# A change to a kernel

A Trainium2 kernel in raw Bass. Each change is traced through the code before it is run; then its result is given, and at the end why.

## The kernel

This version passes the check below. Parts that the changes do not touch are left out, as marked.

~~~python
import numpy as np
import concourse.bass as bass
from concourse import mybir
from collections import namedtuple
from contextlib import ExitStack
F32 = mybir.dt.float32
BF16 = mybir.dt.bfloat16
I32 = mybir.dt.int32
ALU = mybir.AluOpType
ACT = mybir.ActivationFunctionType
AX = mybir.AxisListType.X
P = 128
D = 192
# ... lines 14 to 16 left out
S = 256
W = 64
T = S // P
FF = 768
FC = FF // P
FS = 384
FSC = FS // P
E = 16
NST = 2
# ... lines 26 to 29 left out
XROW = SIG0 + E
NEG_BAND = -1.0e30
NEG_KEY = -1.0e30
M_FLOOR = -4.0e9
SCALE = 0.25
ST = (0, 1)
BAND_COLS = [(0, 0, 192), (192, 64, 192)]
CAUSAL_Q = [(0, 0, 128), (128, 0, 256)]
CAUSAL_K = [(0, 0, 256), (256, 128, 128)]
SCOLS = 384
# ... lines 40 to 42 left out
TOK_BACK_LINKS = 6
MASK_LINKS = 1
# ... lines 45 to 50 stand in the diff
Turn = namedtuple("Turn", "s it pair wqk wv wb wf")
PROD = (6, 10, 13)
LEAD = 2
def constants():
    def cols(ranges, fn):
        m = np.zeros((P, SCOLS), np.float32)
        for t, (c, f0, w) in enumerate(ranges):
# ... lines 58 to 68 left out
    far = cols(BAND_COLS, lambda a, b: np.where((np.abs(a // W - b // W) <= 1) & (np.abs(a - b) > W), -NEG_BAND, 0.0))
# ... lines 70 to 84 left out
    before = same & (r[:, None] < r[None, :])
# ... lines 86 to 96 left out
def wait_apart(eng, sem, value, held, held_value):
    eng.lower_val(value)
    eng.wait_ge(held, held_value)
    eng.wait_ge(sem, value)
class Semaphores:
    def __init__(self, nc):
        self.nc, self.all = nc, []
    def __call__(self, name):
        self.all.append(self.nc.alloc_semaphore(name))
        return self.all[-1]
    def lift(self, sems):
        for s in sems:
            self.nc.sync.sem_inc(s, 1)
        self.nc.all_engine_barrier()
    def close(self):
        self.nc.clear_and_free_semaphores(self.all)
        self.nc.all_engine_barrier()
        self.all = []
class Phase:
    def __init__(self, sems, counts, tag, lifted):
        self.n, self.lifted = counts, lifted
        self.sem = {k: [sems(f"{tag}_{k}{s}") for s in ST] for k in counts}
        sems.lift([x for k in lifted for x in self.sem[k]])
    def value(self, key, it, k=None):
        n = self.n[key]
        return it * n + ((n if k is None else k) + (key in self.lifted))
    def wait(self, eng, key, s, it, k=None):
        assert k != 0 or key in self.lifted, key
        eng.wait_ge(self.sem[key][s], self.value(key, it, k))
    def wait_apart(self, eng, key, s, it, k, held, held_value):
        wait_apart(eng, self.sem[key][s], self.value(key, it, k), held, held_value)
    def inc(self, ins, key, s):
        ins.then_inc(self.sem[key][s], 16 if key in ("h_in", "am_in", "h_st", "x_st", "y_st", "s_st", "xp", "mr", "mT", "r_in") else 1)
def build(nc, a, out, B, L, V):
    ctx = ExitStack()
    with ctx:
        N = B * S
        NT = N // P
        PAIRS = B // NST
        NIT = L * PAIRS
        CAP = N // E * 2
        hbuf = nc.dram_tensor("hbuf", [(L + 1) * N + NST * S, D], F32, kind="Internal").ap()
        xs = nc.dram_tensor("xs", [N, XROW], F32, kind="Internal").ap()
# ... lines 140 to 274 stand in the diff
    NIT = L * PAIRS
    with ExitStack() as ctx:
        sb = lambda name, shape, dt: ctx.enter_context(nc.sbuf_tensor(name, shape, dt))
        sbs = lambda name, shape, dt: [sb(f"{name}{s}", shape, dt) for s in ST]
        sem = Semaphores(nc)
        banks = [ctx.enter_context(nc.psum_tensor(f"banks{s}", [P, 4, 512], F32)) for s in ST]
# ... lines 281 to 291 left out
        eye = sb("eye", [P, P], F32)
        eyeb = sb("eyeb", [P, P], BF16)
        maskf = sb("maskf", [P, 4, SCOLS], F32)
        maskb = sb("maskb", [P, 4, SCOLS], BF16)
        far = sb("far", [P, SCOLS + T], F32)
        rope = sb("rope", [P, T, 3, DH], F32)
        kb_i = sb("kb_i", [P, NT], I32)
        kb = sb("kb", [P, NT + T], F32)
        amc = sb("amc", [P, NT], F32)
        live = sb("live", [P, NT + T], F32)
        amp = sb("amp", [P, NT], F32)
        half = sb("half", [P, T], F32)
        hcur = sbs("hcur", [P, T, D], F32)
# ... lines 305 to 328 left out
        hout = sbs("hout", [P, T, D], F32)
        stt = sbs("stt", [P, T, 6], F32)
        mv = sbs("mv", [P, T, 2], F32)
        ve = sbs("ve", [P, T], F32)
# ... lines 333 to 338 stand in the diff
        sig = sbs("sig", [P, T, E], F32)
# ... lines 340 to 345 stand in the diff
            aT_ps=1, aT=1, wo_ps=1, var1=1, rstd1=1, h1=1, h1T_ps=1, h1T=1)
        ctx.callback(sem.close)
        layer_sems = Semaphores(nc)
        tok = Phase(layer_sems, dict(
# ... lines 350 to 355 stand in the diff
            for c in range(2):
                for t in range(T):
                    last = nc.tensor.transpose(dst[0:DC, c * S + t * P:c * S + (t + 1) * P],
                                               src[:, t, c * DC:(c + 1) * DC], eye[:])
            return last
        def pe_hidden_T(ph, pe, G, F, causal):
# ... lines 362 to 364 left out
            ph.wait(pe, "x0" if causal else "h_in", s, G.it)
# ... lines 366 to 429 left out
        def pe_products(ph, pe, K, g, kcols):
# ... lines 431 to 437 left out
            at = (g % 2) * S
# ... lines 439 to 478 left out
        def up_cols(ph, f):
            at = f * P if ph is tok else (f % 2) * FS + (f // 2) * P
# ... lines 481 to 701 left out
        class Chain:
            def __init__(self, ph, dve, turn, key):
                self.ph, self.dve, self.key, self.s, self.k = ph, dve, key, turn.s, 0
                self.base = turn.it * ph.n[key]
            def link(self, fn):
                if self.k:
                    self.wait()
                self.inc(fn())
            def inc(self, ins):
                self.k += 1
                ins.then_inc(self.ph.sem[self.key][self.s], 1)
            def wait(self):
                self.dve.wait_ge(self.ph.sem[self.key][self.s], self.base + self.k)
            def wait_apart(self, held, held_value):
                wait_apart(self.dve, self.ph.sem[self.key][self.s], self.base + self.k, held, held_value)
            def end(self):
                assert self.k == self.ph.n[self.key], (self.key, self.k)
# ... lines 719 to 798 left out
        def dve_row_max(ph, dve, F, p, qcols):
            s = F.s
            ph.wait(dve, "sc1", s, F.it, 2 * p + 2)
            src, at = banks[s][:, 2 * (p % 2):2 * (p % 2) + 2, :], slice(2 * p, 2 * p + 2)
# ... lines 803 to 838 left out
        def input_norm_begin(ph, dve, turn):
            ch = Chain(ph, dve, turn, "nl")
            ph.wait(dve, "h_in", turn.s, turn.it)
            norm_stats(ch, hcur[turn.s])
            norm_mean(ch)
            norm_var(ch, "var0", 1e-5)
# ... lines 845 to 851 stand in the diff
                dve_sums(ph, dve, bc, K, amp[:, bass.ds(K.pair * (NST * T) + s * T, T)])
                dve_divide(ph, dve, bc, K, True)
            if F:
# ... lines 855 to 860 stand in the diff
                bc.inc(nc.vector.tensor_tensor(flat_tok(h1[s]), bank[s][1][:, 0:2 * D], flat_tok(resid[s]), ALU.add))
                bc.wait()
# ... lines 863 to 868 left out
                bc.end()
            if G:
                ph.wait(dve, "qk", G.s, G.it)
                second = Chain(ph, dve, G, "sl")
# ... lines 873 to 878 stand in the diff
                ph.wait(dve, "w2_ps", b, B.it)
                ph.wait(dve, "hb2", b, B.it)
                ph.wait(dve, "h_st", b, B.it, 0)
                ph.inc(nc.vector.tensor_tensor(flat_tok(hout[b]), bank[1 - b][0][:, 0:2 * D], flat_tok(resid2[b]), ALU.add),
# ... lines 883 to 967 left out
        def pool_rstd(ph, pool, turn, var, done):
            s = turn.s
            ph.wait(pool, var, s, turn.it)
            ph.inc(nc.gpsimd.tensor_tensor(rstd[s][:], ve[s][:], half[:], ALU.pow), done, s)
        def pool_masks(ph, pool, F):
            s = F.s
            mc = Chain(ph, pool, F, "ml")
            ph.wait(pool, "am_in", s, F.it)
            ph.wait(pool, "h1", s, F.it, 0)
            mc.inc(nc.gpsimd.tensor_tensor(amb[s][:], far[:, 0:SCOLS], amb[s][:], ALU.mult))
# ... lines 978 to 986 stand in the diff
                pool.wait_ge(w_back, K.wb)
# ... lines 988 to 993 stand in the diff
            if F:
                input_rstd(ph, pool, F.s, F.it + 1)
            if K:
                pool_rstd(ph, pool, K, "var1", "rstd1")
        def sp_maxima(ph, sp, F, held, held_value):
# ... lines 999 to 1002 left out
            ph.wait_apart(sp, "mr", s, F.it, None, held, held_value)
            sp.wait_ge(held, held_value)
# ... lines 1005 to 1025 stand in the diff
                    turn(0, it, n, l))
            half_of(tok, eng, new(1, it + 2, 0), new(0, it + 2, 0), turn(1, it + 1, n + 1, l), turn(0, it + 1, n + 1, l),
                    turn(1, it, n, l))
            half_of(tok, eng, new(0, it + 3, 1), new(1, it + 2, 0), new(0, it + 2, 0), turn(1, it + 1, n + 1, l),
# ... lines 1030 to 1032 left out
        def causal_layer(eng, half_of, ph):
# ... lines 1034 to 1038 left out
            with eng.Fori(0, PAIRS - 2) as i:
                half_of(ph, eng, seq(0, i + 2), seq(1, i + 1), seq(0, i + 1), seq(1, i), seq(0, i))
                half_of(ph, eng, seq(1, i + 2), seq(0, i + 2), seq(1, i + 1), seq(0, i + 1), seq(1, i))
            n = PAIRS - 1
            half_of(ph, eng, None, seq(1, n), seq(0, n), seq(1, n - 1), seq(0, n - 1))
# ... lines 1044 to 1066 stand in the diff
                nc.vector.memset(stack[s][:, :, 1, :, DC + 1:DC + 3], -1.0).then_inc(c_ok, 1)
            nc.vector.memset(ve[0][:], 1.0).then_inc(c_ok, 1)
            nc.vector.memset(ve[1][:], 1.0).then_inc(c_ok, 1)
            for s in ST:
                nc.vector.memset(hTa[s][DC:DC + 1], 1.0)
# ... lines 1072 to 1097 stand in the diff
                    tok.wait_apart(sp, "h1", s, F.it, 0, c_in, 112)
                    rows = hbuf[bass.ds(F.it * (NST * S) + s * S, S), :]
                    tok.inc(sp.dma_start(resid[s][:], rows.rearrange("(t p) d -> p t d", p=P)), "r_in", s)
                def transposes(V, K):
# ... lines 1102 to 1104 left out
                    tok.wait_apart(sp, "stk", s, V.it, None, c_in, 112)
                    if K:
                        tok.wait(sp, "sc2", K.s, K.it)
                    sp.wait_ge(c_in, 112)
# ... lines 1109 to 1111 left out
                def load_masks(F):
                    tok.wait_apart(sp, "ms", F.s, F.it, None, c_in, 112)
                    load_am(F.pair + 1, F.s)
                def store(B):
                    s = B.s
                    tok.wait_apart(sp, "h2", s, B.it, None, c_in, 112)
                    rows = hbuf[bass.ds((B.it + PAIRS) * (NST * S) + s * S, S), :]
                    tok.inc(sp.dma_start(rows.rearrange("(t p) d -> p t d", p=P), hout[s][:]), "h_st", s)
                def load_qk(l):
                    sp.dma_start(wqk[:], a["wqkv"][bass.ds(l, 1), :, :, 0:2 * D].rearrange("o p c n -> (o p) c n")).then_inc(w_qk, 16)
                def load_v(l):
                    sp.dma_start(wv[:], a["wqkv"][bass.ds(l, 1), :, :, 2 * D:3 * D].rearrange("o p c n -> (o p) c n")).then_inc(w_v, 16)
                def load_back(l):
                    sp.dma_start(wo[:], a["wo"][bass.ds(l, 1)].rearrange("o p c n -> (o p) c n")).then_inc(w_back, 16)
                    sp.dma_start(vec[:], a["vec"][bass.ds(l, 1), 4 * D:7 * D].to_broadcast([P, 3 * D])).then_inc(w_back, 16)
                def load_ffn(l):
                    for dst, key in ((w1, "w1"), (w2, "w2")):
# ... lines 1129 to 1155 stand in the diff
                        tok.wait_apart(sp, "qk", 1, it + 1, None, c_in, 112)
                        load_qk(l + 1)
                    def next_v():
                        tok.wait_apart(sp, "v", 1, it + 1, None, c_in, 112)
                        load_v(l + 1)
# ... lines 1161 to 1168 stand in the diff
                    half(new(1, it + 2, 0), new(0, it + 2, 0), turn(1, it + 1, -1, l), turn(0, it + 1, n + 1, l),
                         turn(1, it, n, l))
                    half(new(0, it + 3, 1), new(1, it + 2, 0), new(0, it + 2, 0), turn(1, it + 1, n + 1, l),
                         turn(0, it + 1, n + 1, l), next_back)
                    half(new(1, it + 3, 1), new(0, it + 3, 1), new(1, it + 2, 0), new(0, it + 2, 0),
# ... lines 1174 to 1190 stand in the diff
                sp.wait_ge(w_v, 16 * (L + 1))
# ... lines 1192 to 1197 stand in the diff
                    sp.wait_ge(tok.sem["am_in"][s], 16 * (NIT + 1))
                    sp.wait_ge(tok.sem["xp"][s], 32 * NIT + 1)
                    sp.wait_ge(tok.sem["mr"][s], 16 * NIT)
                    sp.wait_ge(tok.sem["mT"][s], 16 * NIT)
# ... lines 1202 to 1217 stand in the diff
                token_layers(pe, tensor_token)
        layer_sems.close()
        car = Phase(sem, dict(
# ... lines 1221 to 1225 left out
        with nc.Block() as block:
            @block.sync
            def _(sp):
                sp.dma_start(gw[:], a["gw"]).then_inc(c_in, 16)
                def load_h(i, s):
                    rows = hbuf[bass.ds(i * (NST * S) + (L * N + s * S), S), :]
                    car.inc(sp.dma_start(hcur[s][:], rows.rearrange("(t p) d -> p t d", p=P)), "h_in", s)
                def sync_half(ph, sp, G, V, F, K, B):
                    if F:
# ... lines 1235 to 1237 left out
                        ph.wait_apart(sp, "h1", s, F.it, 0, c_in, 16 * 8)
                        rows = hbuf[bass.ds(F.it * (NST * S) + (L * N + s * S), S), :]
                        ph.inc(sp.dma_start(resid[s][:], rows.rearrange("(t p) d -> p t d", p=P)), "r_in", s)
                    if V:
# ... lines 1242 to 1244 left out
                        ph.wait_apart(sp, "stk", s, V.it, None, c_in, 16 * 8)
                        if K:
                            ph.wait(sp, "sc2", K.s, K.it)
                        sp.wait_ge(c_in, 16 * 8)
# ... lines 1249 to 1253 left out
                    if B:
                        s = B.s
                        rows = bass.ds(B.it * (NST * S) + s * S, S)
                        ph.wait(sp, "sig", s, B.it)
                        ph.inc(sp.dma_start(xs[rows, :].rearrange("(t p) d -> p t d", p=P), xr[s][:]), "x_st", s)
                        ph.wait_apart(sp, "sT", s, B.it, None, c_in, 16 * 8)
# ... lines 1260 to 1265 left out
                for s in ST:
                    for key, n in (("h_in", PAIRS + 1), ("x_st", PAIRS), ("s_st", PAIRS), ("y_st", PAIRS), ("xp", 2 * PAIRS),
                                   ("mr", PAIRS), ("mT", PAIRS), ("r_in", PAIRS)):
                        sp.wait_ge(car.sem[key][s], 16 * n + (key in car.lifted))
            @block.gpsimd
            def _(pool):
                for s in ST:
                    input_rstd(car, pool, s, 0)
                causal_layer(pool, pool_causal, car)
            @block.scalar
            def _(act):
                act.wait_ge(c_in, 16 * 8)
                causal_layer(act, scalar_causal, car)
            @block.vector
            def _(dve):
                dve.wait_ge(c_in, 16 * 8)
                for s in ST:
                    input_norm_begin(car, dve, Turn(s, 0, 0, None, None, None, None))
                    input_norm_end(car, dve, Turn(s, 0, 0, None, None, None, None))
                causal_layer(dve, vector_causal, car)
            @block.tensor
            def _(pe):
                pe.wait_ge(c_in, 16 * 8)
                causal_layer(pe, tensor_causal, car)
def route(nc, a, xs, sd, ids_d, out, N, CAP):
# ... lines 1291 to 1294 left out
    G = CAP // P
# ... lines 1296 to 1299 left out
    with ExitStack() as ctx:
        sem = Semaphores(nc)
# ... lines 1302 to 1304 left out
        before = sel("before", [P, P], F32)
# ... lines 1306 to 1331 left out
        sb = lambda name, shape, dt: ctx.enter_context(nc.sbuf_tensor("exp_" + name, shape, dt))
        eye = sb("eye_x", [P, P], F32)
# ... lines 1334 to 1360 left out
        chain, blk_in, blk_out, hl_ok, tr_ok, hlT_ok = (sem("s_chain"), sem("s_bin"), sem("s_bout"),
# ... lines 1362 to 1366 left out
        block = ctx.enter_context(nc.Block())
        @block.sync
        def _(sp):
# ... lines 1370 to 1399 left out
        def _(pool):
            def gather(i, u):
                wait_apart(pool, i_in[u], i * 16 + 16, eye_in, 16)
                for g in range(G):
                    pool.indirect_dma_start(xg[u][:, g, :], None, xs,
                                            bass.IndirectOffsetOnAxis(ap=idx[u][:, g:g + 1], axis=0)
                                            ).then_inc(g_in[u], 16)
            def scatter(i, u):
                if not (isinstance(i, int) and i * 2 + u == 0):
                    pool.wait_ge(y_st, (i * 2 + u) * (16 * G))
                for g in range(G):
                    if g % 2 == 0:
                        wait_apart(pool, y_ok, (i * 2 + u) * NX + (g // 2 + 2), eye_in, 16)
                    pool.indirect_dma_start(y_out, bass.IndirectOffsetOnAxis(ap=idx[u][:, g:g + 1], axis=0),
                                            yb[u][:, g, :], None, compute_op=ALU.add).then_inc(y_st, 16)
            pool.wait_ge(eye_in, 16)
            gather(0, 0)
            gather(0, 1)
            for u in U:
                scatter(0, u)
                gather(1, u)
            with pool.Fori(1, E // 2 - 1) as i:
                for u in U:
                    scatter(i, u)
                    gather(i + 1, u)
            for u in U:
                scatter(E // 2 - 1, u)
        @block.scalar
        def _(act):
            def read_xT(e):
                for k in range(1, NX, 2):
                    act.wait_ge(xT_ps, e * NX + k + 1)
                    nc.scalar.copy(xT[:, :, k * 2 * P:(k + 1) * 2 * P], ps_x[k % 2][:].rearrange("p (c n) -> p c n", c=2)
                                   ).then_inc(xT_s, 1)
            def gates(e):
                for k in range(NF):
                    act.wait_ge(g_ps, e * NF + k + 1)
                    act.wait_ge(hid_ok, e * NF + max(k, 1))
                    nc.scalar.activation(sg[k % 2][:], ps_g[k % 2][:], ACT.Silu).then_inc(sg_ok, 1)
            read_xT(0)
            with act.Fori(0, E // 2 - 1) as i:
                for u in U:
                    gates(i * 2 + u)
                    read_xT(i * 2 + (u + 1))
            gates(E - 2)
            read_xT(E - 1)
            gates(E - 1)
        @block.vector
        def _(dve):
# ... lines 1449 to 1468 left out
            def link(ins):
                n[0] += 1
                ins.then_inc(chain, 1)
                dve.wait_ge(chain, n[0])
# ... lines 1473 to 1583 left out
        def _(pe):
# ... lines 1585 to 1622 left out
            def gate_up(i, u):
# ... lines 1624 to 1627 left out
                def piece(n, c, top, start, stop):
# ... lines 1629 to 1635 left out
                    rows = slice(0, D64) if top else slice(D64, P)
# ... lines 1637 to 1654 left out
            def ids(j, u):
# ... lines 1656 to 1701 left out
def kernel(**inputs):
# ... lines 1703 to 1705 left out
    tok = {k[len("L0_tok_"):]: v for k, v in g.items() if k.startswith("L0_tok_")}
    B = g["x"].shape[0]
    L = tok["Wq"].shape[0]
    V = tok["emb_word"].shape[0]
# ... lines 1710 to 1744 left out
~~~

## The check

Each version is built for the chip and then run in the instruction-level simulator with its race detector on. The run must end, and the outputs must be finite and agree with the reference within bounds. A version can fail by a data race, a semaphore race, a deadlock, NaN or inf, wrong values, a read of memory that it has not written, or a refusal by the build. The simulator fills memory that was never written with NaN and refuses most reads of bytes that still belong to an earlier tile. The race detector takes semaphore waits and drains, with what follows from them, as order. Queue order serves between TensorE's matmuls and transposes, except in the row-tile case below; on another engine it does not order a compute instruction's write after an earlier compute instruction's read, whatever the distance. It also counts as data races, when nothing orders them, two engines on one PSUM bank and 32-partition quadrant, reads included; two matmuls from different row tiles of one tiling mode into one bank and quadrant; and two Pool instructions in which different Q7 cores both read or both write the same 16 partitions, the cores being counted from each operand's start partition. A wait on an engine's compute instruction covers its earlier compute instructions. Most reads of SBUF or PSUM bytes last written under another tensor's name are refused, padding included.

## Change 1, to the kernel above

~~~diff
--- before.py
+++ after.py
@@ -45,6 +45,9 @@
 FFN_LINKS = 3
 CAUSAL_BACK_LINKS = 5
 SCORE_LINKS = 1
+EMBED_LINKS = 4
+FIRST_LINKS = 15
+EMBED_AHEAD = 2
 NPAIR = 3
 UP_BEGIN = (0, 1, 2)
 UP_REST = (3, 4, 5)
@@ -140,135 +143,9 @@
         sd = nc.dram_tensor("sd", [E, N], F32, kind="Internal").ap()
         am_d = nc.dram_tensor("am_d", [B + NST, SCOLS], F32, kind="Internal").ap()
         ids_d = nc.dram_tensor("ids_d", [E, CAP], I32, kind="Internal").ap()
-        embed(nc, a, hbuf, am_d, B, V, (L + 1) * N)
-        tower(nc, a, hbuf, am_d, xs, sd, out, B, L)
+        tower(nc, a, hbuf, am_d, xs, sd, out, B, L, V)
         route(nc, a, xs, sd, ids_d, out, N, CAP)
-def embed(nc, a, hbuf, am_d, B, V, HROWS):
-    N = B * S
-    NT = N // P
-    G = 4
-    STEPS = NT // G
-    PAST = 2
-    MASK_LINKS = 15
-    with ExitStack() as ctx:
-        sb = lambda name, shape, dt: ctx.enter_context(nc.sbuf_tensor("emb_" + name, shape, dt))
-        sem = Semaphores(nc)
-        ids_raw = sb("ids_raw", [P, NT], I32)
-        idf = sb("idf", [P, NT], F32)
-        neg = sb("neg", [P, NT], F32)
-        ids = sb("ids", [P, NT], I32)
-        emb = sb("emb", [P, NT, D], F32)
-        pos = sb("pos", [P, T, D], F32)
-        lnw = sb("lnw", [P, 2 * D], F32)
-        st = [sb(f"st{u}", [P, G, 6], F32) for u in range(2)]
-        mv = [sb(f"mv{u}", [P, G, 2], F32) for u in range(2)]
-        ve = [sb(f"ve{u}", [P, G], F32) for u in range(2)]
-        half = sb("half", [P, G], F32)
-        rstd = [sb(f"rstd{u}", [P, G], F32) for u in range(2)]
-        z = [sb(f"z{u}", [P, G, D], F32) for u in range(2)]
-        mi = sb("mi", [B, S], I32)
-        PADW = S + 2 * W
-        mw = [sb("mw0", [B, PADW], F32), sb("mw1", [B, PADW], F32)]
-        in_sem, row_sem, mask_sem, am_st = sem("e_in"), sem("e_row"), sem("e_mask"), sem("e_amst")
-        ids_ok, gathered = sem("e_ids"), [sem(f"e_gath{g}") for g in range(STEPS)]
-        chain, var_ok, rstd_ok, z_ok, z_out, const_ok = (sem("e_chain"), sem("e_var"), sem("e_rstd"), sem("e_z"),
-                                                         [sem(f"e_zout{u}") for u in range(2)], sem("e_const"))
-        ctx.callback(sem.close)
-        block = ctx.enter_context(nc.Block())
-        @block.sync
-        def _(sp):
-            sp.dma_start(ids_raw[:], a["x"].rearrange("b (t p) -> p (b t)", p=P), allow_slow_non_contiguous=True).then_inc(in_sem, 16)
-            sp.dma_start(pos[:], a["emb_pos"].rearrange("(t p) d -> p t d", p=P)).then_inc(row_sem, 16)
-            sp.dma_start(lnw[:], a["emb_ln"].to_broadcast([P, 2 * D])).then_inc(row_sem, 16)
-            sp.dma_start(mi[:], a["mask"]).then_inc(mask_sem, 16)
-            sp.wait_ge(chain, MASK_LINKS)
-            for c, f0, w in BAND_COLS:
-                sp.dma_start(am_d[0:B, c:c + w], mw[0][:, f0:f0 + w]).then_inc(am_st, 16)
-                sp.dma_start(am_d[B:B + NST, c:c + w], mw[0][0:NST, f0:f0 + w]).then_inc(am_st, 16)
-            for g in range(STEPS):
-                sp.wait_ge(z_ok, g + 1)
-                rows = hbuf[g * G * P:(g + 1) * G * P, :]
-                sp.dma_start(rows.rearrange("(t p) d -> p t d", p=P), z[g % 2][:]).then_inc(z_out[g % 2], 16)
-                if g == 0:
-                    rows = hbuf[HROWS:HROWS + G * P, :]
-                    sp.dma_start(rows.rearrange("(t p) d -> p t d", p=P), z[0][:]).then_inc(z_out[0], 16)
-            for u in range(2):
-                sp.wait_ge(z_out[u], 16 * (STEPS // 2 + (u == 0)))
-            sp.wait_ge(am_st, 64)
-        @block.gpsimd
-        def _(pool):
-            nc.gpsimd.memset(half[:], -0.5).then_inc(const_ok, 1)
-            pool.wait_ge(ids_ok, 1)
-            for g in range(STEPS + PAST):
-                if g < STEPS:
-                    for t in range(g * G, (g + 1) * G):
-                        pool.indirect_dma_start(emb[:, t, :], None, a["emb_word"],
-                                                bass.IndirectOffsetOnAxis(ap=ids[:, t:t + 1], axis=0)
-                                                ).then_inc(gathered[g], 16)
-                if g == PAST:
-                    pool.wait_ge(const_ok, 1)
-                if g >= PAST:
-                    u = (g - PAST) % 2
-                    pool.wait_ge(var_ok, g - PAST + 1)
-                    nc.gpsimd.tensor_tensor(rstd[u][:], ve[u][:], half[:], ALU.pow).then_inc(rstd_ok, 1)
-        @block.vector
-        def _(dve):
-            n = [0]
-            def link(ins):
-                n[0] += 1
-                ins.then_inc(chain, 1)
-                dve.wait_ge(chain, n[0])
-            dve.wait_ge(in_sem, 16)
-            link(nc.vector.tensor_copy(idf[:], ids_raw[:]))
-            link(nc.vector.tensor_scalar(neg[:], idf[:], 0.0, float(V), ALU.is_lt, ALU.mult))
-            link(nc.vector.tensor_tensor(idf[:], idf[:], neg[:], ALU.add))
-            link(nc.vector.tensor_scalar(idf[:], idf[:], 0.0, float(V - 1), ALU.max, ALU.min))
-            nc.vector.tensor_copy(ids[:], idf[:]).then_inc(ids_ok, 1)
-            link(nc.vector.memset(mw[0][:], 0.0))
-            dve.wait_ge(mask_sem, 16)
-            link(nc.vector.tensor_scalar(mw[0][:, W:W + S], mi[:], 0, None, ALU.is_gt))
-            src = 0
-            for sh in (1, 2, 4, 8, 16, 32, 64):
-                width = PADW - sh
-                nc.vector.tensor_copy(mw[1 - src][:, width:PADW], mw[src][:, width:PADW])
-                link(nc.vector.tensor_tensor(mw[1 - src][:, 0:width], mw[src][:, 0:width],
-                                             mw[src][:, sh:sh + width], ALU.max))
-                src = 1 - src
-            link(nc.vector.tensor_tensor(mw[0][:, 0:S], mw[1][:, 0:S], mw[1][:, 1:S + 1], ALU.max))
-            link(nc.vector.tensor_scalar(mw[0][:, 0:S], mw[0][:, 0:S], -1.0, 1.0, ALU.mult, ALU.add))
-            assert n[0] == MASK_LINKS, n
-            dve.wait_ge(row_sem, 32)
-            def moments(g):
-                u, e = g % 2, emb[:, g * G:(g + 1) * G, :]
-                e4 = e.rearrange("p (c t) d -> p c t d", t=T)
-                dve.wait_ge(gathered[g], 16 * G)
-                link(nc.vector.tensor_tensor(e4, e4, pos[:].unsqueeze(1).to_broadcast([P, G // T, T, D]), ALU.add))
-                for t in range(G):
-                    last = nc.vector.bn_stats(st[u][:, t, :], e[:, t, :])
-                link(last)
-                for t in range(G):
-                    last = nc.vector.bn_aggr(mv[u][:, t, :], st[u][:, t, :])
-                link(last)
-                nc.vector.tensor_scalar(ve[u][:], mv[u][:, :, 1], 1e-12, None, ALU.add).then_inc(var_ok, 1)
-            def normalise(g):
-                u, e = g % 2, emb[:, g * G:(g + 1) * G, :]
-                for t in range(G):
-                    last = nc.vector.scalar_tensor_tensor(e[:, t, :], e[:, t, :], mv[u][:, t, 0:1], lnw[:, 0:D],
-                                                          ALU.subtract, ALU.mult)
-                link(last)
-                dve.wait_ge(rstd_ok, g + 1)
-                if g >= 2:
-                    dve.wait_ge(z_out[u], 16 * (g // 2 + (u == 0)))
-                for t in range(G):
-                    last = nc.vector.scalar_tensor_tensor(z[u][:, t, :], e[:, t, :], rstd[u][:, t:t + 1], lnw[:, D:2 * D],
-                                                          ALU.mult, ALU.add)
-                last.then_inc(z_ok, 1)
-            moments(0)
-            for g in range(STEPS):
-                if g + 1 < STEPS:
-                    moments(g + 1)
-                normalise(g)
-def tower(nc, a, hbuf, am_d, xs, sd, out, B, L):
+def tower(nc, a, hbuf, am_d, xs, sd, out, B, L, V):
     N = B * S
     NT = N // P
     PAIRS = B // NST
@@ -333,6 +210,21 @@
         rstd = sbs("rstd", [P, T], F32)
         shift = sbs("shift", [P, T], F32)
         zero = sb("zero", [P, 1], F32)
+        ids_raw = sb("ids_raw", [P, NT], I32)
+        idf = sb("idf", [P, NT], F32)
+        neg = sb("neg", [P, NT], F32)
+        ids = sb("ids", [P, NT + T], I32)
+        pos = sb("pos", [P, T, D], F32)
+        lnw = sb("lnw", [P, 2 * D], F32)
+        est = sbs("est", [P, T, 6], F32)
+        emv = sbs("emv", [P, T, 2], F32)
+        eve = sbs("eve", [P, T], F32)
+        erstd = sbs("erstd", [P, T], F32)
+        ring = sbs("ring", [P, T, D], F32)
+        now = sbs("now", [P, T], I32)
+        PADW = S + 2 * W
+        mi = sb("mi", [B, S], I32)
+        mw = [sb("mw0", [B, PADW], F32), sb("mw1", [B, PADW], F32)]
         spare = sbs("spare", [P, 2], F32)
         gw = sb("gw", [P, 2, E], F32)
         xr = sbs("xr", [P, T, XROW], F32)
@@ -340,6 +232,10 @@
         sT = sbs("sT", [E, S], F32)
         w_qk, w_v, w_back, w_ffn = sem("w_qk"), sem("w_v"), sem("w_back"), sem("w_ffn")
         c_in, c_ok, kb_ok, half_ok = sem("c_in"), sem("c_ok"), sem("kb_ok"), sem("half_ok")
+        ids_in, row_in, mask_in, am_st, ids_ok, first = (sem("ids_in"), sem("row_in"), sem("mask_in"), sem("am_st"), sem("ids_ok"),
+                                                         sem("first"))
+        first_in, gathered, z_ok, z_out, now_ok = [[sem(f"{key}{s}") for s in ST] for key in (
+            "first_in", "gathered", "z_ok", "z_out", "now_ok")]
         common = dict(
             h_in=16, r_in=16, hT_ps=1, hT=1, qk_ps=2, v_ps=1, qk=2, v=1, stk=1, xp=32,
             qh=2, sc1=NH, mx=NH // 2, m=1, mr=16, mT=16, sc2=NH, p=NH, pv=NH, ot=1, otT_ps=2, att=1,
@@ -350,6 +246,7 @@
             common, tb=2, am_in=16, ms=1, ml=MASK_LINKS, hb2=1, w1_ps=FC, g=FC, w2_ps=1, r2=1, var2=1, rstd2=1, h2=1,
             h_st=16, sl=TOK_STACK_LINKS, fl=MAX_LINKS, bl=TOK_BACK_LINKS, b2=FFN_LINKS), "t",
             ("h1", "h1T", "r2", "h_st", "xp", "tb"))
+        em = Phase(layer_sems, dict(el=EMBED_LINKS, var=1, rstd=1), "e", ())
         flat_tok = lambda x: x[:].rearrange("p t d -> p (t d)")
         flat_pT = lambda s: pT[s][:].rearrange("p a b -> p (a b)")
         def pe_transposes(src, dst):
@@ -845,7 +742,42 @@
             ch.end()
         def input_norm_end(ph, dve, turn):
             norm_scale(Chain(ph, dve, turn, "nl"), turn.it, hcur[turn.s], h1[turn.s], "rstd0", "x0")
-        def vector_token(ph, dve, G, V, F, K, B):
+        def embed_rows(X):
+            return (hcur if isinstance(X.it, int) and X.it == 0 else ring)[X.s]
+        def embed_moments(dve, X):
+            s, x, ch = X.s, embed_rows(X), Chain(em, dve, X, "el")
+            dve.wait_ge(*((first_in[s], 16 * T) if x is hcur[s] else (gathered[s], X.it * (16 * T))))
+            ch.inc(nc.vector.tensor_tensor(x[:], x[:], pos[:], ALU.add))
+            ch.wait()
+            for t in range(T):
+                last = nc.vector.bn_stats(est[s][:, t, :], x[:, t, :])
+            ch.inc(last)
+            ch.wait_apart(row_in, 32)
+            for t in range(T):
+                last = nc.vector.bn_aggr(emv[s][:, t, :], est[s][:, t, :])
+            ch.inc(last)
+            ch.wait()
+            em.inc(nc.vector.tensor_scalar(eve[s][:], emv[s][:, :, 1], 1e-12, None, ALU.add), "var", s)
+            return ch
+        def embed_normalise(dve, X, ch):
+            s, x = X.s, embed_rows(X)
+            for t in range(T):
+                last = nc.vector.scalar_tensor_tensor(x[:, t, :], x[:, t, :], emv[s][:, t, 0:1], lnw[:, 0:D],
+                                                      ALU.subtract, ALU.mult)
+            ch.inc(last)
+            em.wait(dve, "rstd", s, X.it)
+            ch.wait()
+            for t in range(T):
+                last = nc.vector.scalar_tensor_tensor(x[:, t, :], x[:, t, :], erstd[s][:, t:t + 1], lnw[:, D:2 * D],
+                                                      ALU.mult, ALU.add)
+            ch.end()
+            if x is hcur[s]:
+                last.then_inc(tok.sem["h_in"][s], 16)
+            else:
+                last.then_inc(z_ok[s], 1)
+        def vector_token(ph, dve, G, V, F, K, B, X=None):
+            if X and K:
+                ec = embed_moments(dve, X)
             if K:
                 s = K.s
                 bc = Chain(ph, dve, K, "bl")
@@ -855,6 +787,8 @@
                 dve_maxima(ph, dve, Chain(ph, dve, F, "fl"), F)
             if G:
                 dve_rest(ph, dve, G)
+            if X and K:
+                embed_normalise(dve, X, ec)
             if K:
                 ph.wait(dve, "wo_ps", s, K.it)
                 ph.wait(dve, "r_in", s, K.it)
@@ -873,6 +807,8 @@
                 dve_second(ph, dve, second, G)
                 second.end()
                 dve_stack(ph, dve, G, bass.ds(G.pair * (NST * T) + G.s * T, T))
+            if X and not K:
+                embed_normalise(dve, X, embed_moments(dve, X))
             if B:
                 b = B.s
                 fc = Chain(ph, dve, B, "b2")
@@ -978,9 +914,26 @@
             mc.wait()
             ph.inc(nc.gpsimd.tensor_tensor(mseq[s][:], maskf[:, 1, :], amb[s][:], ALU.add), "ms", s)
             mc.end()
-        def pool_token(ph, pool, G, V, F, K, B):
+        def pool_gather(pool, X):
+            s = X.s
+            early = isinstance(X.it, int) and X.it < EMBED_AHEAD
+            at = ids[:, X.it * (NST * T) + s * T:(X.it + 1) * (NST * T)] if early else now[s]
+            if not early:
+                pool.wait_ge(z_out[s], X.it * 16 + 16)
+                nc.gpsimd.tensor_copy(now[s][:], ids[:, bass.ds(X.it * (NST * T) + s * T, T)]).then_inc(now_ok[s], 1)
+                wait_apart(pool, now_ok[s], X.it - 1, ids_ok, 1)
+            for t in range(T):
+                pool.indirect_dma_start(embed_rows(X)[:, t, :], None, a["emb_word"],
+                                        bass.IndirectOffsetOnAxis(ap=at[:, t:t + 1], axis=0)
+                                        ).then_inc((first_in if embed_rows(X) is hcur[s] else gathered)[s], 16)
+        def pool_embed_rstd(pool, X):
+            em.wait(pool, "var", X.s, X.it)
+            em.inc(nc.gpsimd.tensor_tensor(erstd[X.s][:], eve[X.s][:], half[:], ALU.pow), "rstd", X.s)
+        def pool_token(ph, pool, G, V, F, K, B, X=None):
             if F:
                 pool_masks(ph, pool, F)
+            if X:
+                pool_embed_rstd(pool, X)
             if K:
                 s = K.s
                 pool_rstd(ph, pool, K, "var1", "rstd1")
@@ -988,6 +941,8 @@
                 ph.wait(pool, "h1", s, K.it)
                 ph.inc(nc.gpsimd.tensor_tensor(resid2[s][:], h1[s][:], B2.unsqueeze(1).to_broadcast([P, T, D]), ALU.add),
                        "hb2", s)
+            if X:
+                pool_gather(pool, embed_turn(1 - X.s, X.it + X.s))
             if B:
                 pool_rstd(ph, pool, B, "var2", "rstd2")
         def pool_causal(ph, pool, G, V, F, K, B):
@@ -1005,21 +960,34 @@
             ph.inc(sp.dma_start(qkT[s][DC + 1:DC + 3, 0:NH, :], mrT[s][0:2 * NH].rearrange("p t c -> p (t c)")), "mT", s)
         def turn(s, it, pair, layer):
             return Turn(s, it, pair, (layer + 1) * 16, (layer + 1) * 16, (layer + 1) * 32, (layer + 1) * 64)
-        def token_layers(eng, half_of):
-            half_of(tok, eng, turn(0, 0, 0, 0), None, None, None, None)
-            half_of(tok, eng, turn(1, 0, 0, 0), turn(0, 0, 0, 0), None, None, None)
-            half_of(tok, eng, turn(0, 1, 1, 0), turn(1, 0, 0, 0), turn(0, 0, 0, 0), None, None)
-            half_of(tok, eng, turn(1, 1, 1, 0), turn(0, 1, 1, 0), turn(1, 0, 0, 0), turn(0, 0, 0, 0), None)
-            with eng.Fori(0, L - 1) as l:
+        def embed_turn(s, it):
+            return Turn(s, it, None, None, None, None, None)
+        def token_layers(eng, half_of, embeds=False):
+            X = lambda s, it: (embed_turn(s, it + EMBED_AHEAD),) if embeds else ()
+            half_of(tok, eng, turn(0, 0, 0, 0), None, None, None, None, *X(0, 0))
+            half_of(tok, eng, turn(1, 0, 0, 0), turn(0, 0, 0, 0), None, None, None, *X(1, 0))
+            half_of(tok, eng, turn(0, 1, 1, 0), turn(1, 0, 0, 0), turn(0, 0, 0, 0), None, None, *X(0, 1))
+            half_of(tok, eng, turn(1, 1, 1, 0), turn(0, 1, 1, 0), turn(1, 0, 0, 0), turn(0, 0, 0, 0), None, *X(1, 1))
+            if embeds:
+                with eng.Fori(0, PAIRS - 2 - EMBED_AHEAD) as i:
+                    two_halves(eng, half_of, 0, i, X)
+                with eng.Fori(PAIRS - 2 - EMBED_AHEAD, PAIRS - 2) as i:
+                    two_halves(eng, half_of, 0, i)
+                layer_end(eng, half_of, 0, False)
+            with eng.Fori(1 if embeds else 0, L - 1) as l:
                 token_layer(eng, half_of, l, False)
             token_layer(eng, half_of, L - 1, True)
+        def two_halves(eng, half_of, l, i, X=lambda s, it: ()):
+            it = l * PAIRS + i
+            half_of(tok, eng, turn(0, it + 2, i + 2, l), turn(1, it + 1, i + 1, l), turn(0, it + 1, i + 1, l),
+                    turn(1, it, i, l), turn(0, it, i, l), *X(0, it + 2))
+            half_of(tok, eng, turn(1, it + 2, i + 2, l), turn(0, it + 2, i + 2, l), turn(1, it + 1, i + 1, l),
+                    turn(0, it + 1, i + 1, l), turn(1, it, i, l), *X(1, it + 2))
         def token_layer(eng, half_of, l, last):
             with eng.Fori(0, PAIRS - 2) as i:
-                it = l * PAIRS + i
-                half_of(tok, eng, turn(0, it + 2, i + 2, l), turn(1, it + 1, i + 1, l), turn(0, it + 1, i + 1, l),
-                        turn(1, it, i, l), turn(0, it, i, l))
-                half_of(tok, eng, turn(1, it + 2, i + 2, l), turn(0, it + 2, i + 2, l), turn(1, it + 1, i + 1, l),
-                        turn(0, it + 1, i + 1, l), turn(1, it, i, l))
+                two_halves(eng, half_of, l, i)
+            layer_end(eng, half_of, l, last)
+        def layer_end(eng, half_of, l, last):
             n, it = PAIRS - 2, l * PAIRS + (PAIRS - 2)
             new = lambda s, it, pair: None if last else turn(s, it, pair, l + 1)
             half_of(tok, eng, new(0, it + 2, 0), turn(1, it + 1, n + 1, l), turn(0, it + 1, n + 1, l), turn(1, it, n, l),
@@ -1044,23 +1012,37 @@
             half_of(ph, eng, None, None, seq(1, n), seq(0, n), seq(1, n - 1))
             half_of(ph, eng, None, None, None, seq(1, n), seq(0, n))
             half_of(ph, eng, None, None, None, None, seq(1, n))
-        def setup_dve(dve):
-            dve.wait_ge(c_in, 16 * 7)
-            nc.vector.tensor_copy(eyeb[:], eye[:]).then_inc(c_ok, 1)
-            nc.vector.tensor_copy(maskb[:], maskf[:]).then_inc(c_ok, 1)
-            nc.vector.memset(kb[:, NT:], 0.0).then_inc(c_ok, 1)
-            nc.vector.tensor_scalar(kb[:, 0:NT], kb_i[:], 0, -NEG_KEY, ALU.is_gt, ALU.mult).then_inc(kb_ok, 1)
-            nc.vector.memset(live[:, NT:], 1.0)
-            nc.vector.tensor_scalar(live[:, 0:NT], amc[:], -1.0, 1.0, ALU.mult, ALU.add)
-            nc.vector.tensor_tensor(amp[:].rearrange("p (b t) -> p b t", t=T), amc[:].rearrange("p (b t) -> p b t", t=T),
-                                    far[:, SCOLS:].unsqueeze(1).to_broadcast([P, NT // T, T]), ALU.mult)
-            dve.wait_ge(kb_ok, 1)
-            nc.vector.tensor_scalar(kb[:, 0:NT], kb[:, 0:NT], NEG_KEY, None, ALU.add).then_inc(c_ok, 1)
+        def first_dve(dve):
+            n = [0]
+            def link(ins):
+                n[0] += 1
+                ins.then_inc(first, 1)
+                dve.wait_ge(first, n[0])
+            dve.wait_ge(ids_in, 16)
+            nc.vector.memset(ids[:, NT:], 0)
+            link(nc.vector.tensor_copy(idf[:], ids_raw[:]))
+            link(nc.vector.tensor_scalar(neg[:], idf[:], 0.0, float(V), ALU.is_lt, ALU.mult))
+            link(nc.vector.tensor_tensor(idf[:], idf[:], neg[:], ALU.add))
+            link(nc.vector.tensor_scalar(idf[:], idf[:], 0.0, float(V - 1), ALU.max, ALU.min))
+            nc.vector.tensor_copy(ids[:, 0:NT], idf[:]).then_inc(ids_ok, 1)
+            link(nc.vector.memset(mw[0][:], 0.0))
+            dve.wait_ge(mask_in, 16)
+            link(nc.vector.tensor_scalar(mw[0][:, W:W + S], mi[:], 0, None, ALU.is_gt))
+            src = 0
+            for sh in (1, 2, 4, 8, 16, 32, 64):
+                width = PADW - sh
+                nc.vector.tensor_copy(mw[1 - src][:, width:PADW], mw[src][:, width:PADW])
+                link(nc.vector.tensor_tensor(mw[1 - src][:, 0:width], mw[src][:, 0:width],
+                                             mw[src][:, sh:sh + width], ALU.max))
+                src = 1 - src
+            link(nc.vector.tensor_tensor(mw[0][:, 0:S], mw[1][:, 0:S], mw[1][:, 1:S + 1], ALU.max))
+            link(nc.vector.tensor_scalar(mw[0][:, 0:S], mw[0][:, 0:S], -1.0, 1.0, ALU.mult, ALU.add))
+            assert n[0] == FIRST_LINKS, n
             for s in ST:
                 nc.vector.memset(vaug[s][:], 0.0)
                 nc.vector.memset(mrow[s][:], 0.0)
                 nc.vector.memset(stack[s][:, :, :, :, DC:], 0.0).then_inc(kb_ok, 1)
-            dve.wait_ge(kb_ok, 3)
+            dve.wait_ge(kb_ok, 2)
             for s in ST:
                 nc.vector.memset(vaug[s][:, :, :, DH:DH + 1], 1.0)
                 nc.vector.memset(stack[s][:, :, 0, :, DC:DC + 1], 1.0)
@@ -1072,26 +1054,61 @@
                 nc.vector.memset(hT[s][DC:DC + 1], 1.0)
             nc.vector.memset(zero[:], 0.0)
             nc.vector.memset(rstd[0][:], 1.0).then_inc(c_ok, 1)
+            dve.wait_ge(row_in, 32)
+        def setup_dve(dve):
+            dve.wait_ge(c_in, 16 * 7)
+            nc.vector.tensor_copy(eyeb[:], eye[:]).then_inc(c_ok, 1)
+            nc.vector.tensor_copy(maskb[:], maskf[:]).then_inc(c_ok, 1)
+            nc.vector.memset(kb[:, NT:], 0.0).then_inc(c_ok, 1)
+            nc.vector.tensor_scalar(kb[:, 0:NT], kb_i[:], 0, -NEG_KEY, ALU.is_gt, ALU.mult).then_inc(kb_ok, 1)
+            nc.vector.memset(live[:, NT:], 1.0)
+            nc.vector.tensor_scalar(live[:, 0:NT], amc[:], -1.0, 1.0, ALU.mult, ALU.add)
+            nc.vector.tensor_tensor(amp[:].rearrange("p (b t) -> p b t", t=T), amc[:].rearrange("p (b t) -> p b t", t=T),
+                                    far[:, SCOLS:].unsqueeze(1).to_broadcast([P, NT // T, T]), ALU.mult)
+            dve.wait_ge(kb_ok, 3)
+            nc.vector.tensor_scalar(kb[:, 0:NT], kb[:, 0:NT], NEG_KEY, None, ALU.add).then_inc(c_ok, 1)
             dve.wait_ge(c_ok, 9)
         with nc.Block() as block:
             @block.sync
             def _(sp):
+                sp.dma_start(ids_raw[:], a["x"].rearrange("b (t p) -> p (b t)", p=P), allow_slow_non_contiguous=True).then_inc(ids_in, 16)
+                sp.dma_start(mi[:], a["mask"]).then_inc(mask_in, 16)
+                sp.dma_start(pos[:], a["emb_pos"].rearrange("(t p) d -> p t d", p=P)).then_inc(row_in, 16)
+                sp.dma_start(lnw[:], a["emb_ln"].to_broadcast([P, 2 * D])).then_inc(row_in, 16)
                 sp.dma_start(eye[:], a["c_eye"]).then_inc(c_in, 16)
                 sp.dma_start(maskf[:], a["c_masks"].rearrange("m p c -> p m c")).then_inc(c_in, 16)
                 sp.dma_start(far[:], a["c_far"]).then_inc(c_in, 16)
                 sp.dma_start(rope[:], a["c_rope"]).then_inc(c_in, 16)
                 sp.dma_start(kb_i[:], a["mask"].rearrange("b (t p) -> p (b t)", p=P), allow_slow_non_contiguous=True).then_inc(c_in, 16)
-                for t in range(T):
-                    c = BAND_COLS[t][0] + t * P - BAND_COLS[t][1]
-                    sp.dma_start(amc[:].rearrange("p (b t) -> p b t", t=T)[:, :, t], am_d[0:B, c:c + P].rearrange("b p -> p b"),
-                                 allow_slow_non_contiguous=True).then_inc(c_in, 16)
+                def set_up():
+                    sp.wait_ge(first, FIRST_LINKS)
+                    for c, f0, w in BAND_COLS:
+                        sp.dma_start(am_d[0:B, c:c + w], mw[0][:, f0:f0 + w]).then_inc(am_st, 16)
+                        sp.dma_start(am_d[B:B + NST, c:c + w], mw[0][0:NST, f0:f0 + w]).then_inc(am_st, 16)
+                    sp.wait_ge(am_st, 64)
+                    for t in range(T):
+                        c = BAND_COLS[t][0] + t * P - BAND_COLS[t][1]
+                        sp.dma_start(amc[:].rearrange("p (b t) -> p b t", t=T)[:, :, t], am_d[0:B, c:c + P].rearrange("b p -> p b"),
+                                     allow_slow_non_contiguous=True).then_inc(c_in, 16)
                 def load_h(it_in, s):
                     rows = hbuf[bass.ds(it_in * (NST * S) + s * S, S), :]
                     tok.inc(sp.dma_start(hcur[s][:], rows.rearrange("(t p) d -> p t d", p=P)), "h_in", s)
                 def load_am(pair, s):
                     tok.inc(sp.dma_start(amb[s][:], am_d[bass.ds(pair * NST + s, 1), :].to_broadcast([P, SCOLS])), "am_in", s)
-                def load_hidden(G):
+                def first_rows(s):
+                    sp.wait_ge(tok.sem["h_in"][s], 16)
+                    for r in (0, (L + 1) * N):
+                        rows = hbuf[r + s * S:r + (s + 1) * S, :]
+                        sp.dma_start(rows.rearrange("(t p) d -> p t d", p=P), hcur[s][:]).then_inc(z_out[s], 16)
+                def store_rows(X):
+                    s = X.s
+                    wait_apart(sp, z_ok[s], X.it, c_in, 112)
+                    rows = hbuf[bass.ds(X.it * (NST * S) + s * S, S), :]
+                    sp.dma_start(rows.rearrange("(t p) d -> p t d", p=P), ring[s][:]).then_inc(z_out[s], 16)
+                def load_hidden(G, embedded):
                     tok.wait_apart(sp, "hT_ps", G.s, G.it, None, c_in, 112)
+                    if embedded:
+                        wait_apart(sp, z_out[G.s], G.it * 16 + 48, c_in, 112)
                     load_h(G.it + 1, G.s)
                 def load_residual(F):
                     s = F.s
@@ -1129,27 +1146,30 @@
                         sp.dma_start(dst[:], a[key][bass.ds(l, 1)].rearrange("o p c n -> (o p) c n")).then_inc(w_ffn, 16)
                     sp.dma_start(vec2[:], a["vec"][bass.ds(l, 1), 7 * D:9 * D].to_broadcast([P, 2 * D])).then_inc(w_ffn, 16)
                     sp.dma_start(b1[:], a["b1"][bass.ds(l, 1)].rearrange("o p n -> (o p) n")).then_inc(w_ffn, 16)
-                def half(G, V, F, K, B, load=None):
+                def half(G, V, F, K, B, load=None, embedded=False, X=None):
                     if F:
                         load_residual(F)
                     if V:
                         transposes(V, K)
                     if G:
-                        load_hidden(G)
+                        load_hidden(G, embedded)
                     if F:
                         sp_maxima(tok, sp, F, c_in, 112)
                         load_masks(F)
+                    if X:
+                        store_rows(X)
                     if load:
                         load()
                     if B:
                         store(B)
-                def layer(l, last):
-                    def two(i, load=None):
+                X = lambda s, it: embed_turn(s, it + EMBED_AHEAD)
+                def layer(l, last, embeds=False):
+                    def two(i, load=None, embedded=False, embed=False):
                         it = l * PAIRS + i
                         half(turn(0, it + 2, i + 2, l), turn(1, it + 1, i + 1, l), turn(0, it + 1, i + 1, l),
-                             turn(1, it, i, l), turn(0, it, i, l))
+                             turn(1, it, i, l), turn(0, it, i, l), None, embedded, X(0, it + 2) if embed else None)
                         half(turn(1, it + 2, i + 2, l), turn(0, it + 2, i + 2, l), turn(1, it + 1, i + 1, l),
-                             turn(0, it + 1, i + 1, l), turn(1, it, i, l), load)
+                             turn(0, it + 1, i + 1, l), turn(1, it, i, l), load, embedded, X(1, it + 2) if embed else None)
                     n, it = PAIRS - 2, l * PAIRS + (PAIRS - 2)
                     new = lambda s, it, pair: None if last else turn(s, it, pair, l + 1)
                     def next_qk():
@@ -1161,8 +1181,14 @@
                     def next_back():
                         tok.wait_apart(sp, "hb2", 1, it + 1, None, c_in, 112)
                         load_back(l + 1)
-                    with sp.Fori(0, PAIRS - 3) as i:
-                        two(i)
+                    if embeds:
+                        with sp.Fori(0, PAIRS - 2 - EMBED_AHEAD) as i:
+                            two(i, None, True, True)
+                        for i in range(PAIRS - 2 - EMBED_AHEAD, PAIRS - 3):
+                            two(i, None, True)
+                    else:
+                        with sp.Fori(0, PAIRS - 3) as i:
+                            two(i)
                     two(PAIRS - 3, next_qk)
                     half(new(0, it + 2, 0), turn(1, it + 1, n + 1, l), turn(0, it + 1, -1, l), turn(1, it, n, l),
                          turn(0, it, n, l), next_v)
@@ -1174,17 +1200,22 @@
                          turn(1, it + 1, n + 1, l))
                     load_ffn(l + 1)
                 load_qk(0)
+                load_v(0)
+                set_up()
                 for s in ST:
-                    load_h(0, s)
                     load_am(0, s)
-                load_v(0)
+                for s in ST:
+                    first_rows(s)
+                for s in ST:
+                    store_rows(embed_turn(s, 1))
                 load_back(0)
                 load_ffn(0)
-                half(turn(0, 0, 0, 0), None, None, None, None)
-                half(turn(1, 0, 0, 0), turn(0, 0, 0, 0), None, None, None)
-                half(turn(0, 1, 1, 0), turn(1, 0, 0, 0), turn(0, 0, 0, 0), None, None)
-                half(turn(1, 1, 1, 0), turn(0, 1, 1, 0), turn(1, 0, 0, 0), turn(0, 0, 0, 0), None)
-                with sp.Fori(0, L - 1) as l:
+                half(turn(0, 0, 0, 0), None, None, None, None, None, True, X(0, 0))
+                half(turn(1, 0, 0, 0), turn(0, 0, 0, 0), None, None, None, None, True, X(1, 0))
+                half(turn(0, 1, 1, 0), turn(1, 0, 0, 0), turn(0, 0, 0, 0), None, None, None, True, X(0, 1))
+                half(turn(1, 1, 1, 0), turn(0, 1, 1, 0), turn(1, 0, 0, 0), turn(0, 0, 0, 0), None, None, True, X(1, 1))
+                layer(0, False, True)
+                with sp.Fori(1, L - 1) as l:
                     layer(l, False)
                 layer(L - 1, True)
                 sp.wait_ge(w_qk, 16 * (L + 1))
@@ -1192,6 +1223,8 @@
                 sp.wait_ge(w_back, 32 * (L + 1))
                 sp.wait_ge(w_ffn, 64 * (L + 1))
                 for s in ST:
+                    sp.wait_ge(gathered[s], 16 * T * (PAIRS - s))
+                    sp.wait_ge(z_out[s], 16 * (PAIRS + 1))
                     sp.wait_ge(tok.sem["h_st"][s], 16 * NIT + 1)
                     sp.wait_ge(tok.sem["h_in"][s], 16 * (NIT + 1))
                     sp.wait_ge(tok.sem["r_in"][s], 16 * NIT)
@@ -1202,16 +1235,30 @@
             @block.gpsimd
             def _(pool):
                 nc.gpsimd.memset(half[:], -0.5).then_inc(half_ok, 1)
+                pool.wait_ge(ids_ok, 1)
+                for it in range(2):
+                    for s in ST:
+                        pool_gather(pool, embed_turn(s, it))
                 pool.wait_ge(half_ok, 1)
+                for it in range(2):
+                    for s in ST:
+                        pool_embed_rstd(pool, embed_turn(s, it))
+                pool_gather(pool, embed_turn(0, 2))
                 pool.wait_ge(c_ok, 9)
-                token_layers(pool, pool_token)
+                token_layers(pool, pool_token, True)
             @block.scalar
             def _(act):
                 token_layers(act, scalar_token)
             @block.vector
             def _(dve):
-                setup_dve(dve)
-                token_layers(dve, vector_token)
+                first_dve(dve)
+                for it in range(2):
+                    ec = [embed_moments(dve, embed_turn(s, it)) for s in ST]
+                    for s in ST:
+                        embed_normalise(dve, embed_turn(s, it), ec[s])
+                    if it == 0:
+                        setup_dve(dve)
+                token_layers(dve, vector_token, True)
             @block.tensor
             def _(pe):
                 pe.wait_ge(c_ok, 9)
~~~

### Trace

1. The diff in order.
- Constants EMBED_LINKS=4, FIRST_LINKS=15, EMBED_AHEAD=2. `embed` is removed and `tower` takes V.
- New SBUF: ids_raw, idf, neg, ids [P,NT+T], pos, lnw, est, emv, eve, erstd, ring, now, mi, mw.
- New semaphores: ids_in, row_in, mask_in, am_st, ids_ok, first, and pairs first_in, gathered, z_ok, z_out, now_ok; phase `em` with el, var, rstd.
- DVE gains embed_moments and embed_normalise; Pool gains pool_gather and pool_embed_rstd.
- token_layers is split, and layer 0 is peeled for embedding engines.
- Setup is split into first_dve and setup_dve. SP gains set_up, first_rows, store_rows and an `embedded` wait. End waits are added.

2. Setup counts. `first` gets 4 id links, 1 memset, 1 mask, 7 shifts and 2 final links, which is 15 and matches FIRST_LINKS. kb_ok gets 2 from the stack memsets (wait 2), then 1 from the kb write (wait 3). c_ok gets 2 from the -1.0 memsets, 2 from ve and 1 from rstd[0] in first_dve, then eyeb, maskb, the kb pad and kb: 9. c_in gets eye, maskf, far, rope, kb_i and two amc loads, 7×16=112. All agree.

3. Are inputs written before reading? ids_raw is behind `ids_in` 16, mi behind `mask_in` 16, and pos and lnw behind `row_in` 32 at the end of first_dve. am_d is stored after `first` 15, and `am_st` 64 precedes both the amc loads and load_am. The pad `ids[:, NT:]` is set before the instruction that raises ids_ok, and a wait on that instruction covers it. half is behind half_ok.

4. Chain count for `el`. embed_moments makes three incs (add, bn_stats, bn_aggr); embed_normalise makes one, and `ch.end()` sees 4. The reads of emv follow `ch.wait()` at 3; the second in-place pass on x follows a wait at 4. At the next trip, bn_stats overwrites est after a wait on the add, which is later than the old bn_aggr; bn_aggr overwrites emv after a wait on bn_stats. eve is rewritten after DVE has waited for the previous rstd. erstd is rewritten after the next var, an instruction later than the DVE reads. Closed.

5. z_out by hand for one s. first_rows adds 32 and store of row 1 makes 48. Pool's gather for it=2 waits 2·16+16=48: everything so far landed, so ring is free. Store 2 makes 64; gather 3 waits 64. Several DMAs share z_out only before 48, and the values waited are full totals. The next store needs z_ok, which needs gathered, which needs that total, so no later increment can fill it early. Final total is 32+16(PAIRS-1)=16(PAIRS+1), as the end wait says. z_ok is 1 at it=1 and store_rows waits X.it; they agree.

6. Gather coverage. X=(0,2) gathers (1,2), X=(1,2) gathers (0,3), and (0,2) is gathered beforehand. The peeled halves use X.it 2 and 3; the loop i=0..PAIRS-5 uses 4..PAIRS-1. The last X=(1,PAIRS-1) gathers (0,PAIRS), using ids columns NT..NT+1, inside the pad. Completed ring gathers are PAIRS for s=0 and PAIRS-1 for s=1, which is `16 * T * (PAIRS - s)`. The DVE wait of X.it·32 is reached with no later gather in flight. The Trainium skill's warning in its DMA page about sharing a semaphore between DMAs in flight is met, since each wait is for all issued.

7. Is `now[s]` overwritten while an indirect DMA still reads its indices? The copy waits for z_out of row it-1, which lies behind gathered for it-1. now_ok is 1 at it=2 and the wait is X.it-1. Ordered.

8. hbuf and hcur. load_hidden for G.it=0 waits 48, so both stores out of hcur are done and row 1 is in DRAM. G.it=1 waits 64, with row 2 stored. A middle trip, G.it=5, waits 128, which is 32+16·6: row 6. The last embedded trip i=PAIRS-4 has G.it=PAIRS-2 and waits 16(PAIRS+1), reached. two(PAIRS-3) has embedded False, so no impossible value is waited. load_residual for (s,0) comes a half after load_hidden for (s,0), which already waited 48. The spare rows at (L+1)·N get both s, as the removed code wrote 512 rows.

9. h_in is now raised by 16 from DVE once and then by DMAs. The first load_h follows hT_ps and z_out 48, both after h_in 16, so no DMA increment can satisfy the first wait. The Trainium skill advises a dedicated DMA semaphore that is 0 at first use and 1 for compute; yet lifted h_st and xp are already 1 before DMAs here. The printed lines show no refusal of a DVE increment of 16. This remains a doubt, not a failure.

10. Deadlock at start. SP: set_up needs only first_dve. DVE does it=0 moments after Pool's gathers, then setup_dve with c_in 112 from SP, then it=1. SP: h_in, then z_ok 1, then z_out 48. Pool's gather (0,2) then passes. In half 1 SP waits hT_ps, then z_ok[0]≥2. DVE reaches X(0,2) after G; Pool computes rstd from its var. No cycle.

11. Deadlock in a full half. DVE first waits gathered[X], issued by Pool one half earlier, needing SP's store two halves back. embed_normalise waits for Pool's rstd, which follows pool_masks(F). That needs h1 from K one half earlier. Pool's var1 wait follows its embed rstd, as DVE's order does. Pool's gather (1-s) waits for SP's store of the previous half, and rstd2 comes after. SP's store_rows precedes store(B), whose h2 DVE produces later. Consistent.

12. Types and shapes. Row order in ids is column it·4+s·2+t, matching b=it·2+s, and pos is [P,T,D] per sequence. Operands are in SBUF and legal on their engines. Added SBUF is about 12 KiB per partition; the existing total cannot be formed from the printed lines. The 22 new semaphores raise a count whose full list is left out. Trip counts need PAIRS>4 and L>2; B and L are not printed.

13. No fault follows from the printed lines. The riskiest access is load_h reading hbuf row it+1 and overwriting hcur, closed by `wait_apart(sp, z_out[G.s], G.it * 16 + 48, c_in, 112)`. Doubt remains over space, the loop bounds and the DVE increment of 16. The forecast is that it will pass.

Verdict before the run: it passes the check (chance of passing: 77 in 100).

### Result

The version passed the check. It also gave the right result on a Trainium2 chip.

## Why change 1 passed

A near version failed with a data race:

~~~text
RaceCondition: Single-core race (core 0)
WRITE(now0) without proper synchronization with prior op READ(now0) that updates gathered0 to 16, but this WRITE only waited on gathered0 >= 0.
Prior Instruction I-1349 :  PL DMACopy out=[dt.float32@hcur0_set:[[384, 128], [1, 192]]] in=[dt.float32@in_emb_word_set:[[192, 8000], [1, 192]], dt.int32@now0_set:[[2, 128], [1, 1]], R[Pool_last_index_1347]] queue=qPoolDynamic mode=Copy oob_is_err=True cce_op=AluOpType.bypass single_packet=False ant_dge_precooked=False  update:S[gathered0]+=16
Current Instruction I-1361 :  PL TensorCopy out=[dt.int32@now0_set:[[2, 128], [1, 2]]] in=[dt.int32@ids_set+4:[[66, 128], [1, 2]]]  update:S[e_now0]++1
~~~

From that version to this one (the hunks that bear on the fault; 5 others are left out):

~~~diff
--- before.py
+++ after.py
@@ -916,11 +917,14 @@
         def pool_gather(pool, X):
             s = X.s
-            if not (isinstance(X.it, int) and X.it < 2):
+            early = isinstance(X.it, int) and X.it < EMBED_AHEAD
+            at = ids[:, X.it * (NST * T) + s * T:(X.it + 1) * (NST * T)] if early else now[s]
+            if not early:
                 pool.wait_ge(z_out[s], X.it * 16 + 16)
-            em.inc(nc.gpsimd.tensor_copy(now[s][:], ids[:, bass.ds(X.it * (NST * T) + s * T, T)]), "now", s)
-            em.wait(pool, "now", s, X.it)
+                nc.gpsimd.tensor_copy(now[s][:], ids[:, bass.ds(X.it * (NST * T) + s * T, T)]).then_inc(now_ok[s], 1)
+                wait_apart(pool, now_ok[s], X.it - 1, ids_ok, 1)
             for t in range(T):
                 pool.indirect_dma_start(embed_rows(X)[:, t, :], None, a["emb_word"],
-                                        bass.IndirectOffsetOnAxis(ap=now[s][:, t:t + 1], axis=0)).then_inc(gathered[s], 16)
+                                        bass.IndirectOffsetOnAxis(ap=at[:, t:t + 1], axis=0)
+                                        ).then_inc((first_in if embed_rows(X) is hcur[s] else gathered)[s], 16)
         def pool_embed_rstd(pool, X):
             em.wait(pool, "var", X.s, X.it)
~~~

The place that could most easily break is the reuse of the index tile `now[s]` while an indirect gather still reads it. The near version filled `now[s]` for trips 0 and 1 too, and its `if not (isinstance(X.it, int) and X.it < 2)` skipped the `z_out` wait for those trips, so neither copy waited for anything that covered the gathers. Its message names the pair: a DMACopy into hcur0 with indices from now0, which is the trip-0 gather, and a TensorCopy reading `ids_set+4` into now0. Column 4 is it=1, s=0, and the copy had `waited on gathered0 >= 0`.

Here `early` makes trips 0 and 1 index `ids` directly through `at`, so no copy touches `now[s]`. From trip 2, `pool.wait_ge(z_out[s], X.it * 16 + 16)` stands before the copy. It waits for the store of row it-1, which follows `z_ok`, which follows DVE's wait on `gathered` for that row. So the old index reads are over.

The deciding rule, from the message and the DMA skill page, is that a Pool DMA counts as finished once its completion semaphore is waited for, not at its issue. Queue position does not do it. The separate `first_in` leaves `gathered` counting ring gathers only.

The trace in hindsight. The forecast was right. Step 7 decided it: the z_out wait before the copy, with now_ok at 1 for it=2, both recounted and correct. It leaves out the `early` branch that keeps trips 0 and 1 off `now[s]`, the very trips of the near fault.

Step 8 is false in one place: load_residual "comes a half after load_hidden". For (0,0), load_hidden runs in the first half and F in the third, two halves later; the order it claims still holds.

The other counts stand: 15, 112, 48, 64, 128, 16(PAIRS+1) and 22 semaphores.

Step 12 left space, B and L open, and step 9 the DVE increment of 16 on h_in. The result settles that the build and check accept all of them, and the chip run was right too.

To carry over. When index tiles for indirect DMAs are refilled in a pipelined gather, check for each trip, the unguarded first ones included, which completion wait covers the previous gather's index read before the refill.
